# A change to a kernel

A Trainium2 kernel in raw Bass. Each change is traced through the code before it is run; then its result is given, and at the end why.

## The inputs

From the reference program:

~~~python
kernel_name = 'mk_gnn_preln_d2_gnn_r8_10aee3'
~~~

The reference program's inputs, by name, type and shape:

~~~text
x: float32 [6250, 160]
src: int32 [106250]
dst: int32 [106250]
edge_attr_4: float32 [106250, 4]
edge_attr_64: float32 [106250, 64]
node_vec1: float32 [6250, 1]
L0_gnn_lin1_ws: float32 [64, 64]
L0_gnn_lin1_wv: float32 [32, 32]
L0_gnn_fc_w1: float32 [64, 64]
L0_gnn_fc_w2: float32 [64, 224]
L0_gnn_sc_ws: float32 [64, 96]
L0_gnn_sc_wv: float32 [32, 32]
L0_gnn_lin2_ws: float32 [96, 96]
L0_gnn_lin2_wv: float32 [128, 32]
L1_gnn_Wm_ss: float32 [64, 64]
L1_gnn_Wm_vv: float32 [32, 64]
L1_gnn_Wm_sv: float32 [64, 32]
L1_gnn_Wm_vs: float32 [32, 32]
L1_gnn_Lm_s: float32 [64, 64]
L1_gnn_Lm_v: float32 [32, 32]
L1_gnn_Wu_ss: float32 [64, 64, 64]
L1_gnn_Wu_vv: float32 [32, 32, 64]
L1_gnn_Wu_sv: float32 [64, 32, 32]
L1_gnn_Wu_vs: float32 [32, 64, 32]
L1_gnn_Lu_s: float32 [64, 64]
L1_gnn_Lu_v: float32 [32, 32]
~~~

## The kernel

This version passes the check below. Parts that the changes do not touch are left out, as marked.

~~~python
from contextlib import ExitStack
import concourse.bass as bass
from concourse import mybir
F32 = mybir.dt.float32
BF16 = mybir.dt.bfloat16
I32 = mybir.dt.int32
ALU = mybir.AluOpType
ACT = mybir.ActivationFunctionType
AX = mybir.AxisListType
ds = bass.ds
TE = 125
S, V = 64, 32
C = S + 3 * V
W5 = 2 * S + 3 * V
MSG = 2 * S + 9 * V
PRE = S + V + 3 * V
G = 5
BT = 2 * G
PAIRS = BT // 2
WIN = 16
GWIN = 64
MAPS = 5
MSG_BANKS = 5
TABLES = G
CB = 5
HIDA, HIDB = 3 * TE, 2 * TE
NC = 2 * TE
# ... lines 28 to 31 left out
INV64, INV32, INV_SQRT2048 = 0.015625, 0.03125, 0.022097086912079608
def spread(ap, axis, n):
    ap = ap.unsqueeze(axis)
    shape = list(ap.shape)
    shape[axis] = n
    return ap.to_broadcast(shape)
# ... lines 38 to 40 left out
    def __init__(self, engine, sem, base=0):
        self.engine, self.sem, self.base, self.n = engine, sem, base, 0
# ... lines 43 to 47 left out
def build(nc, a):
    N = a["x"].shape[0]
    T = a["src_t"].shape[1]
# ... lines 51 to 58 left out
        h1=dram("h1_d", [N, C]), kept1=dram("kept1", [N, C]), scalars1_t=dram("scalars1_t", [S, N]),
# ... lines 60 to 62 left out
        parts_t=dram("parts_t", [96, 5, N], BF16),
    )
    with ExitStack() as top:
        def sb(ctx, name, shape, dt=F32):
            return ctx.enter_context(nc.sbuf_tensor(name, shape, dt))
        def ps(ctx, name, shape, dt=F32):
            return ctx.enter_context(nc.psum_tensor(name, shape, dt))
        def sems(prefix, names):
            return {n: top.enter_context(nc.semaphore(prefix + n)) for n in names.split()}
# ... lines 72 to 74 left out
        s["window"] = [top.enter_context(nc.semaphore(f"edge_window{t}")) for t in range(BT)]
# ... lines 76 to 79 left out
        ident = sb(top, "ident", [128, 128])
        ident_b = sb(top, "ident_b", [128, 128], BF16)
        zeros_b = sb(top, "zeros_b", [128, 512], BF16)
        with ExitStack() as edges:
# ... lines 84 to 117 left out
            with ExitStack() as layer:
                b = dict(
# ... lines 120 to 124 left out
                    turned=sb(layer, "turned_sb", [WIN * MAPS, 2, TE]), msg=sb(layer, "msg1", [TE, BT, C]),
# ... lines 126 to 133 left out
def setup_stage(nc, a, d, e, sems, ident, ident_b, n_pass, N, T, passes_max):
    q = sems("setup_", "iotas rows loaded chain found worst stored back")
    PG = T // BT
    with ExitStack() as ctx:
        def sb(name, shape, dt=F32):
            return ctx.enter_context(nc.sbuf_tensor(name, shape, dt))
        dst_i, rows_i, rows = sb("dst_i", [TE, T], I32), sb("rows_i", [PG, BT, TE], I32), sb("rows", [PG, BT, TE])
# ... lines 141 to 144 left out
        with nc.Block() as block:
            @block.sync
            def _(sp):
# ... lines 148 to 168 left out
            def _(pool):
# ... lines 170 to 175 left out
            def _(dve):
# ... lines 177 to 229 left out
def by_component(ap):
    return ap.rearrange("p b (c i) -> p b i c", i=3)
def node_blocks(ap):
    return ap.rearrange("(k b p) f -> p k b f", b=CB, p=TE)
def project_stage(nc, a, d, sb_in, ps_in, sems, ident, N):
    q = sems("proj_", "loaded0 loaded1 loaded2 weights stats aggr var std inv normed h turned h_t mm out stored0 stored1")
    BLOCKS, K = N // TE, N // (TE * CB)
    ROW = C + PRE
    with ExitStack() as ctx:
# ... lines 239 to 244 left out
        rows = sb_in(ctx, "rows_out", [TE, 2, CB, ROW])
        w_s, w_v = sb_in(ctx, "w_s0", [S, S + 96]), sb_in(ctx, "w_v0", [96, 192])
        node_w = sb_in(ctx, "node_w", [TE, N // TE])
        turned, out = ps_in(ctx, "turned", [128, 4, 512]), ps_in(ctx, "proj", [128, 4, 512])
        x_dram, table_dram, own_dram = node_blocks(a["x"]), node_blocks(d["table0"]), node_blocks(d["own0"])
        loaded, stored = [q["loaded0"], q["loaded1"], q["loaded2"]], [q["stored0"], q["stored1"]]
        def chunk_of(ap, k):
            return ap[:, k:k + 1, :, :].rearrange("p k b f -> p (k b) f")
        with nc.Block() as block:
            @block.sync
            def _(sp):
                def load(k):
                    sp.dma_start(x[:, k % 3, :, :], chunk_of(x_dram, k)).then_inc(loaded[k % 3], 16)
# ... lines 258 to 276 left out
            def _(dve):
# ... lines 278 to 301 left out
                dve.tensor_scalar(w_v[:, :], w_v[:, :], V ** -0.5, None, ALU.mult).then_inc(q["weights"], 1)
# ... lines 303 to 315 left out
            def _(act):
# ... lines 317 to 344 left out
            def _(pe):
                def turn(j):
                    pe.wait_ge(q["h"], j + 1)
                    pe.wait_ge(q["h_t"], j - 3 if j >= 3 else 0)
                    k, b = divmod(j, CB)
                    pe.transpose(turned[0:96, j % 4, 0:TE], h[:, k % 2, b, 0:96], ident[0:TE, 0:TE])
                    pe.transpose(turned[0:96, j % 4, TE:2 * TE], h[:, k % 2, b, S:C], ident[0:TE, 0:TE]) \
                        .then_inc(q["turned"], 1)
# ... lines 353 to 413 left out
def layer0_start(nc, a, d, sems, b, e):
    q = sems("w0_", "loaded scaled")
    cleared = sems("clear_", "cleared")["cleared"]
    with nc.Block() as block:
        @block.sync
        def _(sp):
# ... lines 420 to 424 left out
        def _(act):
# ... lines 426 to 428 left out
            N = d["h1"].shape[0]
# ... lines 430 to 432 left out
        def _(pool):
# ... lines 434 to 436 left out
        def _(dve):
# ... lines 438 to 447 left out
def layer0_pass(nc, a, d, s, e, b, T):
# ... lines 449 to 452 left out
    OUT_S, OUT_V = HIDA + 9, HIDA + 9 + GWIN
    part_cols = [(0, 2 * S)] + [(2 * S + 3 * V * i, 3 * V) for i in range(3)]
    with nc.Block() as block:
        @block.sync
        def _(sp):
            def load(k, part):
                lo, n = (0, HIDA) if part == 0 else (HIDA, HIDB)
                sp.dma_start(es[:, lo:lo + n], es_dram[:, ds((HIDA + HIDB) * k + lo, n)]) \
                    .then_inc(s["es_a"] if part == 0 else s["es_b"], 16)
# ... lines 462 to 472 left out
        def _(pool):
            gather_edges(pool, s, e, gathered, d["table0"], T, s["products"])
        @block.vector
        def _(dve):
# ... lines 477 to 519 left out
            def body(i, more):
                ch = Chain(dve, s["chain"], 4 * i + 1)
                fold_group(2 * i, 1, ch)
                products(i, 1)
                make_onehots(dve, ch, s, s["scattered"], e, hot, i, 1)
                products(i, 2)
                add_group(2 * i)
                products(i, 3)
                fold_group(2 * i + 1, 0, ch)
                products(i, 4)
                if more:
                    make_onehots(dve, ch, s, s["scattered"], e, hot, i + 1, 0)
                    products(i + 1, 0)
                add_group(2 * i + 1)
# ... lines 534 to 543 left out
        def _(act):
            act.sem_inc(s["evacuated"], 1)
            def hidden(n, part, w_before):
                lo, cols = (0, HIDA) if part == 0 else (HIDA, HIDB)
# ... lines 548 to 566 left out
        def _(pe):
            def hidden(n, part, load_sem, k, added):
                lo, cols = (0, HIDA) if part == 0 else (HIDA, HIDB)
# ... lines 570 to 573 left out
            def weights(p, hid_ready, freed):
# ... lines 575 to 588 left out
            def scatter(i, t, off):
                g, k = t // G, t % G
                pe.wait_ge(s["products"], BT * i + t + 1 + BT)
                for c, (col, m) in enumerate(part_cols):
                    mm = pe.matmul(acc[0:m, g, c, :, ds(off, WIN)], msg[:, t, col:col + m], hot[:, g, k, 1:5, :],
                                   start=False, stop=(k == G - 1), skip_group_check=True)
                mm.then_inc(s["scattered"], 1)
            def map_group(count, par, hid_act):
# ... lines 597 to 599 left out
                for c in range(3):
                    mm = pe.matmul(hm[V * c:V * c + V, OUT_V:OUT_V + GWIN], b["w_v"][:, :], b["sum_v"][:, par, c, :],
# ... lines 602 to 629 left out
def layer1_start(nc, sems, e, b, N):
    q = sems("w1_", "iotas")
    with ExitStack() as ctx:
        order = ctx.enter_context(nc.sbuf_tensor("order", [TE, TE], I32))
        number = ctx.enter_context(nc.sbuf_tensor("number", [TE, 1], I32))
        with nc.Block() as block:
            @block.gpsimd
            def _(pool):
# ... lines 638 to 640 left out
            def _(dve):
                dve.memset(e["pass_base"][:, :], -float(WIN))
                dve.wait_ge(q["iotas"], 2)
                dve.tensor_scalar(b["before"][:, :], order[:, :], 0.0, None, ALU.is_gt)
                dve.tensor_copy(b["spare"][:, :], number[:, :])
def layer1_pass(nc, a, d, s, e, b, T, N):
    BODIES = T // BT
    hot, same, window, turned, msg = b["hot"], b["same"], b["window"], b["turned"], b["msg"]
    turned_ps, msg_ps = b["turned_ps"], b["msg_ps"]
    src_rows_sem = [s["src_rows0"], s["src_rows1"]]
    rows = WIN * MAPS
    LAG = 2
    with nc.Block() as block:
        @block.sync
        def _(sp):
# ... lines 656 to 669 left out
            def body(i, more):
                load_sources(i, 1)
                load_windows(i, 0)
                if more:
                    load_sources(i + 1, 0)
                load_windows(i, 1)
# ... lines 676 to 681 left out
        def _(dve):
            chain = Chain(dve, s["based"])
            dve.sem_inc(s["turned"], BT)
# ... lines 685 to 710 left out
        def _(pe):
            def turn(i, t):
                g, k = t // G, t % G
                if k == 0:
                    pe.wait_ge(s["onehots"], 2 * i + g + 1)
                pe.wait_ge(s["turned_out"], BT * i + t + 1)
                pe.matmul(turned_ps[0:rows, t % 2, 0:TE], hot[:, g, k, :, :].rearrange("p n k -> p (n k)"),
                          same[:, g, k, :], start=True, stop=True).then_inc(s["turned"], 1)
# ... lines 719 to 732 left out
        def _(act):
# ... lines 734 to 751 left out
        def _(pool):
            for i in range(BODIES):
                for t in range(BT):
# ... lines 755 to 760 left out
                    elif i > 0:
                        pool.wait_ge(s["gathered"][t + TABLES], 16 * i)
# ... lines 763 to 767 left out
def middle_stage(nc, a, d, sb_in, ps_in, sems, ident, ident_b, agg_t, N):
    q = sems("mid_", "mark loaded0 loaded1 weights chain copied back pre sig gated var std normed h casts rests kept turned "
# ... lines 770 to 772 left out
    CN = CB * TE
    with ExitStack() as ctx:
# ... lines 775 to 781 left out
        kept, rest = sb_in(ctx, "kept", [TE, 2, CB, C]), sb_in(ctx, "rest", [TE, CB, C])
        parts = sb_in(ctx, "parts", [TE, 2, CB, 5, 3, V], BF16)
        parts_c = sb_in(ctx, "parts_c", [96, 2, 5, CN], BF16)
        hs_t, hv_t = sb_in(ctx, "hs_t", [S, 2, CN]), sb_in(ctx, "hv_t", [96, 2, TE])
        node_w, m_s, m_v = sb_in(ctx, "node_w1", [TE, N // TE]), sb_in(ctx, "m_s", [S, 224]), sb_in(ctx, "m_v", [96, 480])
        maps = sb_in(ctx, "maps", [TE, 2, MAPS * C])
        back, turned = ps_in(ctx, "back", [128, 512]), ps_in(ctx, "turned1", [128, 2, 4, TE + 3])
# ... lines 789 to 791 left out
        loaded, stored = [q["loaded0"], q["loaded1"]], [q["stored0"], q["stored1"]]
        def chunk_of(ap, k):
            return node_blocks(ap)[:, ds(k, 1), :, :].rearrange("p k b f -> p (k b) f")
        with nc.Block() as block:
            @block.sync
            def _(sp):
                sp.dma_start(node_w[:, :], a["node_t"]).then_inc(q["weights"], 16)
                sp.dma_start(m_s[:, :], a["m_s"]).then_inc(q["weights"], 16)
                sp.dma_start(m_v[:, :], a["m_v"]).then_inc(q["weights"], 16)
                def load(k, par):
                    sp.dma_start(x[:, par, :, :], chunk_of(a["x"], k)).then_inc(loaded[par], 16)
                    sp.dma_start(own[:, par, :, :], chunk_of(d["own0"], k)).then_inc(loaded[par], 16)
                def store(k, i, par):
                    sp.wait_ge(q["added"], CB * (2 * i + par + 1))
                    sp.wait_ge(q["parts"], CB * (2 * i + par + 1))
                    sp.wait_ge(q["h_t"], CB * (2 * i + par + 1))
                    sp.dma_start(chunk_of(d["h1"], k), h[:, par, :, :]).then_inc(stored[par], 16)
                    sp.dma_start(chunk_of(d["kept1"], k), kept[:, par, :, :]).then_inc(stored[par], 16)
                    sp.dma_start(d["scalars1_t"][:, ds(k * CN, CN)], hs_t[:, par, :]).then_inc(stored[par], 16)
                    sp.dma_start(d["parts_t"][:, :, ds(k * CN, CN)], parts_c[:, par, :, :]).then_inc(stored[par], 16)
# ... lines 812 to 820 left out
                for par in range(2):
                    sp.wait_ge(stored[par], 64 * BODIES)
            @block.gpsimd
            def _(pool):
                with pool.Fori(0, BODIES) as i:
                    for par in range(2):
                        pool.wait_ge(q["back"], BODY_BLOCKS * i)
                        pool.sem_inc(q["mark"], 1)
                        pool.tensor_copy(agg_c[:, par, :, :], agg_t[:, :, ds((2 * i + par) * CN, CN)]) \
                            .then_inc(q["copied"], 1)
                    for par in range(2):
                        c = 2 * i + par
                        pool.wait_ge(q["h"], c + 1)
                        pool.wait_ge(stored[par], 64 * i)
                        pool.sem_inc(q["mark"], 1)
                        pool.tensor_tensor(kept[:, par, :, :], x1[:, par, :, :], h[:, par, :, :], ALU.add) \
                            .then_inc(q["kept"], 1)
# ... lines 838 to 840 left out
                        for n in range(2):
                            pool.wait_ge(q["casts"], 3 * c + n + 1)
                            pool.wait_ge(q["rests"], 2 * c + n)
                            pool.sem_inc(q["mark"], 1)
# ... lines 845 to 847 left out
            def _(dve):
                dve.wait_ge(q["weights"], 48)
# ... lines 850 to 852 left out
                dve.tensor_scalar(m_v[:, 192:480], m_v[:, 192:480], INV_SQRT32, None, ALU.mult).then_inc(q["gated"], 1)
                with dve.Fori(0, BODIES) as i:
                    chain = Chain(dve, q["chain"], 16 * i)
                    for par in range(2):
                        c = 2 * i + par
                        dve.wait_ge(loaded[par], 32 * i + 32)
# ... lines 859 to 867 left out
                        dve.wait_ge(q["kept"], 2 * i)
                        vec = pre[:, :, 96:PRE].rearrange("p b (i c) -> p b i c", i=3)
# ... lines 870 to 873 left out
                        chain.step(dve.tensor_tensor(
                            x1[:, par, :, S:C].rearrange("p b (i c) -> p b i c", i=3), by_component(x[:, par, :, S:C]),
                            vec, ALU.add))
# ... lines 877 to 882 left out
                    for j in range(BODY_BLOCKS):
                        par, b, k = j // CB, j % CB, BODY_BLOCKS * i + j
                        if b == 0:
                            dve.wait_ge(stored[par], 64 * i)
                            dve.wait_ge(q["kept"], 2 * i + par + 1)
                        dve.wait_ge(q["turned_b"], k + 1)
                        dve.tensor_copy(parts_c[:, par, :, TE * b:TE * b + TE], turned_b[0:96, 0:5, 0:TE]) \
                            .then_inc(q["parts"], 1)
                        dve.wait_ge(q["lin"], k + 1)
                        dve.tensor_tensor(kept[:, par, b, :], kept[:, par, b, :], lin_b[0:TE, j % 2, 192:352], ALU.add)
# ... lines 893 to 897 left out
            def _(act):
                def turned_features(i, j):
                    par, b, k = j // CB, j % CB, BODY_BLOCKS * i + j
                    act.wait_ge(q["turned"], k + 1)
                    act.wait_ge(q["lin"], k - 1 if j >= 2 else BODY_BLOCKS * i)
                    act.activation(hs_t[:, par, TE * b:TE * b + TE], turned[0:S, j % 2, 0, 0:TE], ACT.Copy)
                    act.activation(hv_t[:, j % 2, :], turned[0:96, j % 2, 1, 0:TE], ACT.Copy).then_inc(q["h_t"], 1)
                with act.Fori(0, BODIES) as i:
                    for par in range(2):
# ... lines 907 to 913 left out
                        act.wait_ge(q["turned"], BODY_BLOCKS * i)
                        act.wait_ge(stored[par], 64 * i)
# ... lines 916 to 918 left out
                        by_part = parts[:, par, :, :, :, :].rearrange("p b g a c -> p (b g) a c")
                        h_g = h[:, par, :, :].rearrange("p b (g c) -> p (b g) c", c=V)
                        rest_g = rest[:, :, :].rearrange("p b (g c) -> p (b g) c", c=V)
                        for n in range(3):
                            act.wait_ge(q["rests"], 2 * c + n)
                            act.activation(by_part[:, :, n, :], h_g if n == 0 else rest_g, ACT.Copy) \
                            .then_inc(q["casts"], 1)
                    turned_features(i, 0)
                    for j in range(BODY_BLOCKS):
# ... lines 928 to 934 left out
                        act.activation(by_map[:, 0:5:4, 0:S], lin[:, 0:2 * S].rearrange("p (k f) -> p k f", k=2), ACT.Copy)
                        act.activation(maps[:, j % 2, C + S:C + S + 3 * (C + V)]
                                       .rearrange("p (k f) -> p k f", f=C + V)[:, :, 0:V],
                                       spread(lin[:, 2 * S:2 * S + V], 1, 3), ACT.Copy)
                        act.activation(by_map[:, 1:4, 0:S], lin[:, 160:352].rearrange("p (k f) -> p k f", k=3), ACT.Copy) \
# ... lines 940 to 942 left out
                        act.dma_start(d["maps1"][ds(k * TE, TE), :, :].rearrange("p k f -> p (k f)"), maps[:, j % 2, :]) \
# ... lines 944 to 947 left out
            def _(pe):
                pe.wait_ge(q["gated"], 1)
                def transposes(i, j):
# ... lines 951 to 953 left out
                    pe.transpose(turned[0:96, j % 2, 1, 0:TE], h[:, par, b, S:C], ident[0:TE, 0:TE])
                    pe.transpose(turned[0:S, j % 2, 0, 0:TE], h[:, par, b, 0:S], ident[0:TE, 0:TE]) \
                        .then_inc(q["turned"], 1)
                    pe.wait_ge(q["parts"], k)
                    for g in range(5):
                        mm = pe.transpose(turned_b[0:96, g, 0:TE],
                                          parts[:, par, b, g, :, :].rearrange("p a c -> p (a c)"),
                                          ident_b[0:TE, 0:TE])
                    mm.then_inc(q["turned_b"], 1)
                def products(i, j):
# ... lines 964 to 966 left out
                    pe.wait_ge(q["mapped"], k - 1 if j >= 2 else BODY_BLOCKS * i)
                    hs, hv = hs_t[:, par, TE * b:TE * b + TE], hv_t[:, j % 2, :]
                    for out, left, right in (
                            (lin_a[0:TE, j % 2, 0:160], hs, m_s[:, 0:160]),
                            (lin_b[0:TE, j % 2, 192:256], hs, m_s[:, 160:224]),
                            (lin_a[0:TE, j % 2, 160:352], hv, m_v[:, 0:192]),
                            (lin_b[0:TE, j % 2, 0:192], hv, m_v[:, 192:384]),
                            (lin_b[0:TE, j % 2, 256:352], hv, m_v[:, 384:480])):
                        mm = pe.matmul(out, left, right, start=True, stop=True)
                    mm.then_inc(q["lin"], 1)
                with pe.Fori(0, BODIES) as i:
                    for j in range(BODY_BLOCKS):
                        par, b, k = j // CB, j % CB, BODY_BLOCKS * i + j
                        if b == 0:
                            pe.wait_ge(q["copied"], 2 * i + par + 1)
                        pe.wait_ge(q["pre"], k)
                        for part in range(2):
                            mm = pe.transpose(back[0:TE, 96 * part:96 * part + 96],
                                              agg_c[:, par, part, TE * b:TE * b + TE], ident[0:96, 0:96])
                        mm.then_inc(q["back"], 1)
                    transposes(i, 0)
                    for j in range(BODY_BLOCKS):
                        if j + 1 < BODY_BLOCKS:
# ... lines 990 to 1068 stand in the diff
            def _(pool):
                for part in range(3):
                    pool.iota(sel_i[V * part:V * part + V, :], [[-2, 16], [-1, 2], [0, 64]], base=0,
                              channel_multiplier=1).then_inc(q["iotas"], 1)
                pool.wait_ge(q["scaled"], 1)
                for part in range(3):
# ... lines 1075 to 1197 stand in the diff
                dve.tensor_scalar(sel_s[:, :, :].rearrange("p c n -> p (c n)"), sel_i[:, :], 0.0, None, ALU.is_equal) \
                    .then_inc(q["scaled"], 1)
                dve.wait_ge(q["iotas"], 6)
                dve.tensor_scalar(sel_v[:, :, :].rearrange("p c n -> p (c n)"), sel_i[:, 0:8 * 128], 0.0, None,
# ... lines 1202 to 1252 stand in the diff
    from concourse.bass_utils import run_bass_kernel_spmd
    arrays = layout({k: np.asarray(v) for k, v in inputs.items()})
    nc = bacc.Bacc("TRN2", target_bir_lowering=False, num_devices=1)
    aps = {}
    for name, value in arrays.items():
        aps[name] = nc.dram_tensor("in_" + name, value.shape, mybir.dt.from_np(value.dtype), kind="ExternalInput").ap()
    aps["out"] = nc.dram_tensor("out", arrays["x"].shape, F32, kind="ExternalOutput").ap()
    build(nc, aps)
    r = run_bass_kernel_spmd(nc, [{"in_" + k: v for k, v in arrays.items()}], core_ids=[0])
    return r.results[0]["out"]
def layout(g):
    import numpy as np
    E, N = g["src"].shape[0], g["x"].shape[0]
    T = E // TE
    def f(shape):
        return np.zeros(shape, np.float32)
    def diagonal(*blocks):
        k, m = blocks[0].shape
        out = f((3 * k, 3 * m * len(blocks)))
        for n, w in enumerate(blocks):
            for i in range(3):
                out[k * i:k * i + k, m * (3 * n + i):m * (3 * n + i) + m] = w
        return out
# ... lines 1276 to 1283 left out
    lin2_s[:V], lin2_s[S:] = g["L0_gnn_lin2_ws"][S:], g["L0_gnn_lin2_ws"][:S]
    arrays = {
# ... lines 1286 to 1289 left out
        "node_t": g["node_vec1"].reshape(N // TE, TE).T,
# ... lines 1291 to 1298 left out
        "wu_sv": g["L1_gnn_Wu_sv"].transpose(0, 2, 1).reshape(S, V * V),
        "wu_vs": g["L1_gnn_Wu_vs"].transpose(1, 2, 0).reshape(S, V * V),
    }
    return {k: np.ascontiguousarray(v) for k, v in arrays.items()}
~~~

## The check

Each version is built for the chip and then run in the instruction-level simulator with its race detector on. The run must end, and the outputs must be finite and agree with the reference within bounds. A version can fail by a data race, a semaphore race, a deadlock, NaN or inf, wrong values, a read of memory that it has not written, or a refusal by the build. The simulator fills memory that was never written with NaN and refuses most reads of bytes that still belong to an earlier tile.

## Change 1, to the kernel above

~~~diff
--- before.py
+++ after.py
@@ -990,79 +990,72 @@
                             transposes(i, j + 1)
                         products(i, j)
 def update_stage(nc, a, d, sb_in, ps_in, sems, zeros_b, ident, N):
-    q = sems("upd_", "mark pe_mark loaded0 loaded1 weights iotas scaled chain a_wide turned a_t m rep prod "
-                     "pair_done total_t total terms halved reduced summed out stored0 stored1")
-    CHUNKS, PAIR = N // NC, 2 * NC
-    SS_OPS, VV_OPS = 16, 12
-    OPS = SS_OPS + VV_OPS
-    TERMS_AT, REDUCE_AT = ((0, 2, 4, 6, 8, 10), (16, 17, 19, 20, 22, 23)), ((7, 11, 14), (21, 25, 27))
+    q = sems("upd_", "loaded0 loaded1 weights iotas scaled chain a_wide turned a_t m rep prod done total_t total terms "
+                     "halved quartered reduced summed out stored0 stored1")
+    NB, SS_OPS, VV_OPS = 4, 32, 24
+    NC, OPS = NB * TE, SS_OPS + VV_OPS
+    CHUNKS = -(-N // NC)
+    PERIOD = OPS // NB
+    TERMS_AT, REDUCE_AT, MATRICES_AT = (0, 2, 3, 5, 6, 8), (7, 10, 13), (10, 12)
+    TURN_AT, TOTAL_AT, CLOSE_AT = (34, 37, 40, 43), 3, 5
     with ExitStack() as ctx:
         w_ss, w_vv = sb_in(ctx, "w_ss", [128, 32, S]), sb_in(ctx, "w_vv", [128, 8, S])
-        w_sv, w_vs = sb_in(ctx, "w_sv", [S, V * V]), sb_in(ctx, "w_vs", [S, V * V])
+        w_sv, w_vs = sb_in(ctx, "w_sv", [S, V * V]), sb_in(ctx, "w_vs", [2 * S, V * V])
         sel_i = sb_in(ctx, "sel_i", [96, 16 * 128], I32)
         sel_s, sel_v = sb_in(ctx, "sel_s", [96, 16, 128], BF16), sb_in(ctx, "sel_v", [96, 8, 128], BF16)
         parts = sb_in(ctx, "parts_in", [96, 2, 5, NC], BF16)
-        h_node, kept = sb_in(ctx, "h_node", [TE, 2, 2, C]), sb_in(ctx, "kept_in", [TE, 2, 2, C])
+        h_node, kept = sb_in(ctx, "h_node", [TE, 2, NB, C]), sb_in(ctx, "kept_in", [TE, 2, NB, C])
         hs_t = sb_in(ctx, "hs_t_in", [S, 2, NC])
         a_s = sb_in(ctx, "a_s", [128, 2, NC])
         a_v = sb_in(ctx, "a_v", [128, 2, 3, NC])
-        sums = sb_in(ctx, "sums_in", [TE, 2, TABLES, 2, C])
-        a_wide = sb_in(ctx, "a_wide", [TE, 2, 2, 2 * S + 12 * V])
-        prod = sb_in(ctx, "prod", [128, 3, 2, NC])
+        sums = sb_in(ctx, "sums_in", [TE, 2, TABLES, NB, C])
+        a_wide = sb_in(ctx, "a_wide", [TE, NB, 2 * S + 12 * V])
+        prod = sb_in(ctx, "prod", [128, 3, NC])
         terms = sb_in(ctx, "terms", [TE, 3, V, 2, V])
-        half = sb_in(ctx, "half", [TE, 3 * V, V])
+        half, quarter = sb_in(ctx, "half", [TE, V, V]), sb_in(ctx, "quarter", [TE, 3, V, V // 2])
         total_t = sb_in(ctx, "total_t", [S, NC])
-        vec = sb_in(ctx, "vec", [TE, 2, 96])
-        result = sb_in(ctx, "result", [TE, 2, 2, C])
+        vec = sb_in(ctx, "vec", [TE, NB, 96])
+        result = sb_in(ctx, "result", [TE, 2, NB, C])
         m_ps = ps_in(ctx, "m_ps", [128, 2, V * V])
         rep = ps_in(ctx, "rep", [128, 2, 512])
         total, turned = ps_in(ctx, "total", [128, 512]), ps_in(ctx, "turned2", [128, 512])
         loaded, stored = [q["loaded0"], q["loaded1"]], [q["stored0"], q["stored1"]]
         LOADS = 16 * (4 + TABLES)
-        def turn(c, par):
-            return c // 2 if isinstance(c, int) else (c - par) // 2
+        def blocks(c):
+            return min(NB, (N - NC * c) // TE)
+        def cols(c):
+            return slice(NC * c, NC * c + TE * blocks(c))
         def rows(ap, c):
-            return ap.rearrange("(k b p) f -> p k b f", b=2, p=TE)[:, ds(c, 1), :, :] \
-                .rearrange("p k b f -> p (k b) f")
-        def chunks(engine, body):
-            with engine.Fori(0, CHUNKS // 2) as i:
-                body(2 * i, 0, (2 * i + 1, 1))
-                body(2 * i + 1, 1, (2 * i + 2, 0))
-            body(CHUNKS - 1, 0, None)
-        def source(o):
-            if o < SS_OPS:
-                plane, first = o // 8, 2 * (o % 8)
-                return plane, sel_s, first, None, w_ss, 2 * o
-            i, first = divmod(o - SS_OPS, 4)
-            return 2 + i, sel_v, 2 * first, i, w_vv, 2 * first
+            return ap[cols(c), :].rearrange("(b p) f -> p b f", p=TE)
+        def all_loaded(engine, c):
+            engine.wait_ge(loaded[c % 2], LOADS * (c // 2) + LOADS)
+        def source(h):
+            if h < SS_OPS:
+                return h // 16, sel_s[:, h % 16, :], None, w_ss[:, h, :]
+            i, k = divmod(h - SS_OPS, 8)
+            return 2 + i, sel_v[:, k, :], i, w_vv[:, k, :]
         with nc.Block() as block:
             @block.sync
             def _(sp):
                 sp.dma_start(w_ss[:, :, :], a["wu_ss"].rearrange("(c j) v w -> (j v) c w", j=2)).then_inc(q["weights"], 16)
                 sp.dma_start(w_vv[:, :, :], a["wu_vv"].rearrange("(c j) v w -> (j v) c w", j=4)).then_inc(q["weights"], 16)
                 sp.dma_start(w_sv[:, :], a["wu_sv"]).then_inc(q["weights"], 16)
-                sp.dma_start(w_vs[:, :], a["wu_vs"]).then_inc(q["weights"], 16)
-                def load(c, par):
-                    sp.dma_start(parts[:, par, :, :], d["parts_t"][:, :, ds(c * NC, NC)]).then_inc(loaded[par], 16)
-                    sp.dma_start(h_node[:, par, :, :], rows(d["h1"], c)).then_inc(loaded[par], 16)
+                sp.dma_start(w_vs[S:2 * S, :], a["wu_vs"]).then_inc(q["weights"], 16)
+                def load(c):
+                    par, n, done = c % 2, blocks(c), loaded[c % 2]
+                    sp.dma_start(parts[:, par, :, 0:TE * n], d["parts_t"][:, :, cols(c)]).then_inc(done, 16)
+                    sp.dma_start(h_node[:, par, 0:n, :], rows(d["h1"], c)).then_inc(done, 16)
                     for k in range(TABLES):
-                        sp.dma_start(sums[:, par, k, :, :], rows(d["sums1"][k][0:N, :], c)).then_inc(loaded[par], 16)
-                    sp.dma_start(kept[:, par, :, :], rows(d["kept1"], c)).then_inc(loaded[par], 16)
-                    sp.dma_start(hs_t[:, par, :], d["scalars1_t"][:, ds(c * NC, NC)]).then_inc(loaded[par], 16)
-                def store(c, par):
+                        sp.dma_start(sums[:, par, k, 0:n, :], rows(d["sums1"][k], c)).then_inc(done, 16)
+                    sp.dma_start(kept[:, par, 0:n, :], rows(d["kept1"], c)).then_inc(done, 16)
+                    sp.dma_start(hs_t[:, par, 0:TE * n], d["scalars1_t"][:, cols(c)]).then_inc(done, 16)
+                load(0)
+                load(1)
+                for c in range(CHUNKS):
                     sp.wait_ge(q["out"], c + 1)
-                    sp.dma_start(rows(a["out"], c), result[:, par, :, :]).then_inc(stored[par], 16)
-                load(0, 0)
-                load(1, 1)
-                if CHUNKS > 3:
-                    with sp.Fori(0, CHUNKS // 2 - 1) as i:
-                        for par in range(2):
-                            store(2 * i + par, par)
-                            load(2 * i + 2 + par, par)
-                store(CHUNKS - 3, 0)
-                load(CHUNKS - 1, 0)
-                store(CHUNKS - 2, 1)
-                store(CHUNKS - 1, 0)
+                    sp.dma_start(rows(a["out"], c), result[:, c % 2, 0:blocks(c), :]).then_inc(stored[c % 2], 16)
+                    if c + 2 < CHUNKS:
+                        load(c + 2)
                 sp.wait_ge(stored[0], 16 * (CHUNKS - CHUNKS // 2))
                 sp.wait_ge(stored[1], 16 * (CHUNKS // 2))
             @block.gpsimd
@@ -1075,123 +1068,134 @@
                     pool.iota(sel_i[V * part:V * part + V, 0:8 * 128], [[-4, 8], [-1, 4], [0, 32]], base=0,
                               channel_multiplier=1).then_inc(q["iotas"], 1)
                 pool.wait_ge(q["iotas"], 6)
-                def halve(c, blk):
-                    for i in range(3):
-                        n = 6 * c + 3 * blk + i
-                        pool.wait_ge(q["terms"], n + 1)
-                        pool.wait_ge(q["reduced"], n + 1)
-                        pool.sem_inc(q["mark"], 1)
-                        pool.tensor_tensor(half[:, V * i:V * i + V, :], terms[:, i, :, 0, :], terms[:, i, :, 1, :],
-                                           ALU.add).then_inc(q["halved"], 1)
-                def add_tables(c, par):
-                    pool.wait_ge(loaded[par], LOADS * turn(c, par) + LOADS)
+                def halve(n, i):
+                    k = 3 * n + i
+                    pool.wait_ge(q["terms"], k + 1)
+                    pool.wait_ge(q["quartered"], k)
+                    pool.tensor_tensor(half[:, :, :], terms[:, i, :, 0, :], terms[:, i, :, 1, :], ALU.add) \
+                        .then_inc(q["halved"], 1)
+                    pool.wait_ge(q["halved"], k + 1)
+                    if n > 0:
+                        pool.wait_ge(q["reduced"], k - 2)
+                    pool.tensor_tensor(quarter[:, i, :, :], half[:, :, 0:V // 2], half[:, :, V // 2:V], ALU.add) \
+                        .then_inc(q["quartered"], 1)
+                def add_tables(c):
+                    par, n = c % 2, blocks(c)
+                    all_loaded(pool, c)
                     for k in range(1, TABLES):
                         pool.wait_ge(q["chain"], (TABLES - 1) * c + k - 1)
-                        pool.sem_inc(q["mark"], 1)
-                        pool.tensor_tensor(sums[:, par, 0, :, :], sums[:, par, 0, :, :], sums[:, par, k, :, :], ALU.add) \
-                            .then_inc(q["chain"], 1)
-                def chunk(c, par, following):
-                    halve(c, 0)
-                    if following:
-                        add_tables(*following)
-                    halve(c, 1)
-                pool.sem_inc(q["halved"], 3)
-                add_tables(0, 0)
-                chunks(pool, chunk)
+                        pool.tensor_tensor(sums[:, par, 0, 0:n, :], sums[:, par, 0, 0:n, :], sums[:, par, k, 0:n, :],
+                                           ALU.add).then_inc(q["chain"], 1)
+                add_tables(0)
+                for c in range(CHUNKS):
+                    for b in range(blocks(c)):
+                        for i in range(3):
+                            halve(NB * c + b, i)
+                        if b == 1 and c + 1 < CHUNKS:
+                            add_tables(c + 1)
             @block.scalar
             def _(act):
-                def copies(c, par):
+                def widen(c):
+                    par, n = c % 2, blocks(c)
                     act.wait_ge(q["chain"], (TABLES - 1) * (c + 1))
-                    act.activation(a_wide[:, par, :, 0:2 * S].rearrange("p b (r f) -> p b r f", r=2),
-                                   spread(sums[:, par, 0, :, 0:S], 2, 2), ACT.Copy)
-                    for blk in range(2):
+                    act.wait_ge(q["turned"], 4 * c)
+                    act.activation(a_wide[:, 0:n, 0:2 * S].rearrange("p b (r f) -> p b r f", r=2),
+                                   spread(sums[:, par, 0, 0:n, 0:S], 2, 2), ACT.Copy)
+                    for b in range(n):
                         last = act.activation(
-                            a_wide[:, par, blk, 2 * S:].rearrange("p (i r f) -> p i r f", i=3, r=4),
-                            spread(sums[:, par, 0, blk, S:C].rearrange("p (i f) -> p i f", i=3), 2, 4), ACT.Copy)
+                            a_wide[:, b, 2 * S:].rearrange("p (i r f) -> p i r f", i=3, r=4),
+                            spread(sums[:, par, 0, b, S:C].rearrange("p (i f) -> p i f", i=3), 2, 4), ACT.Copy)
                     last.then_inc(q["a_wide"], 1)
-                    act.wait_ge(q["turned"], 2 * c + 1)
-                    act.activation(a_s[:, par, :], turned[:, 0:NC], ACT.Copy)
-                    act.activation(a_v[:, par, 0, :], turned[:, NC:2 * NC], ACT.Copy).then_inc(q["a_t"], 1)
-                    act.wait_ge(q["turned"], 2 * c + 2)
-                    act.activation(a_v[:, par, 1:3, :], turned[:, 0:2 * NC].rearrange("p (k n) -> p k n", k=2),
-                                   ACT.Copy).then_inc(q["a_t"], 1)
-                def chunk(c, par, following):
-                    if following:
-                        act.wait_ge(q["out"], c)
-                        copies(*following)
-                    act.wait_ge(q["pair_done"], OPS * (c + 1))
-                    act.activation(total_t[:, :], total[0:S, 0:NC], ACT.Copy).then_inc(q["total_t"], 1)
-                copies(0, 0)
-                chunks(act, chunk)
+                def turned_sums(c, r):
+                    par, n = c % 2, TE * blocks(c)
+                    act.wait_ge(q["turned"], 4 * c + r + 1)
+                    act.activation(a_s[:, par, 0:n] if r == 0 else a_v[:, par, r - 1, 0:n], turned[:, 0:n], ACT.Copy) \
+                        .then_inc(q["a_t"], 1)
+                def total_rows(c):
+                    act.wait_ge(q["done"], OPS * (c + 1))
+                    act.wait_ge(q["total"], c)
+                    act.activation(total_t[:, 0:TE * blocks(c)], total[0:S, 0:TE * blocks(c)], ACT.Copy) \
+                        .then_inc(q["total_t"], 1)
+                widen(0)
+                for r in range(4):
+                    turned_sums(0, r)
+                for c in range(CHUNKS):
+                    if c + 1 < CHUNKS:
+                        act.wait_ge(q["done"], OPS * c)
+                        widen(c + 1)
+                        for r in range(4):
+                            turned_sums(c + 1, r)
+                    total_rows(c)
             @block.tensor
             def _(pe):
                 pe.wait_ge(q["scaled"], 6)
-                def matrices(c, par, blk, piece):
+                def matrices(n, piece):
+                    c, b = divmod(n, NB)
                     if piece == 0:
-                        pe.wait_ge(q["terms"], 6 * c + 3 * blk)
-                    n, f = piece // 2, 512 * (piece % 2)
-                    left, right = ((hs_t[:, par], w_sv), (a_s[0:S, par], w_vs))[n]
-                    mm = pe.matmul(m_ps[0:TE, n, f:f + 512], left[:, TE * blk:TE * blk + TE], right[:, f:f + 512],
-                                   start=True, stop=True)
-                    if piece == 3:
+                        pe.wait_ge(q["terms"], 3 * n)
+                        pe.wait_ge(q["a_t"], 4 * c + 1)
+                    f, nodes = 512 * piece, slice(TE * b, TE * b + TE)
+                    for k, left, right in ((0, hs_t[:, c % 2, nodes], w_sv[:, f:f + 512]),
+                                           (1, a_s[S:2 * S, c % 2, nodes], w_vs[S:2 * S, f:f + 512])):
+                        mm = pe.matmul(m_ps[0:TE, k, f:f + 512], left, right, start=True, stop=True)
+                    if piece == 1:
                         mm.then_inc(q["m"], 1)
-                def turn_sums(c, par, pair):
-                    if pair == 0:
-                        pe.wait_ge(loaded[par], LOADS * turn(c, par) + LOADS)
+                def turn_sums(c, r):
+                    if r == 0:
+                        all_loaded(pe, c)
                         pe.wait_ge(q["a_wide"], c + 1)
-                    pe.wait_ge(q["a_t"], 2 * c + pair)
-                    for k in range(2):
-                        for blk in range(2):
-                            first = 128 * (2 * pair + k)
-                            mm = pe.transpose(turned[:, NC * k + TE * blk:NC * k + TE * blk + TE],
-                                              a_wide[:, par, blk, first:first + 128], ident[0:TE, 0:TE])
+                        if c >= 2:
+                            pe.wait_ge(q["summed"], c - 1)
+                    pe.wait_ge(q["a_t"], 4 * c + r)
+                    for b in range(blocks(c)):
+                        mm = pe.transpose(turned[:, TE * b:TE * b + TE], a_wide[:, b, 128 * r:128 * r + 128],
+                                          ident[0:TE, 0:TE])
                     mm.then_inc(q["turned"], 1)
-                def copy_rows(c, par, o):
-                    plane, sel, first, _, _, _ = source(o)
-                    pe.wait_ge(q["prod"], OPS * c + o - 1 if o >= 2 else OPS * c)
-                    for t in range(2):
-                        mm = pe.matmul(rep[:, o % 2, NC * t:NC * t + NC], sel[:, first + t, :], parts[:, par, plane, :],
-                                       start=True, stop=True)
-                    mm.then_inc(q["rep"], 1)
-                def contract(c, o):
-                    _, _, _, _, weight, first = source(o)
-                    pe.wait_ge(q["prod"], OPS * c + o + 1)
-                    for t in range(2):
-                        mm = pe.matmul(total[0:S, 0:NC], weight[:, first + t, :], prod[:, o % 3, t, :],
-                                       start=(o == 0 and t == 0), stop=(o == OPS - 1 and t == 1))
-                    mm.then_inc(q["pair_done"], 1)
-                def chunk(c, par, following):
-                    pe.wait_ge(q["summed"], c)
-                    for o in range(OPS):
-                        contract(c, o)
-                        if o + 2 < OPS:
-                            copy_rows(c, par, o + 2)
-                        if 11 <= o < 15:
-                            matrices(c, par, 1, o - 11)
-                        if following:
-                            if o in (16, 18):
-                                turn_sums(*following, (o - 16) // 2)
-                            if o == OPS - 4:
-                                pe.wait_ge(q["a_t"], 2 * c + 3)
-                            if o >= OPS - 4:
-                                matrices(*following, 0, o - OPS + 4)
-                    if following:
-                        copy_rows(*following, 0)
-                        copy_rows(*following, 1)
+                def copy_rows(g):
+                    c, h = divmod(g, OPS)
+                    if c >= CHUNKS:
+                        return
+                    plane, sel, _, _ = source(h)
+                    n = TE * blocks(c)
+                    if g >= 2:
+                        pe.wait_ge(q["prod"], g - 1)
+                    pe.matmul(rep[:, g % 2, 0:n], sel, parts[:, c % 2, plane, 0:n], start=True, stop=True) \
+                        .then_inc(q["rep"], 1)
+                def contract(g):
+                    c, h = divmod(g, OPS)
+                    _, _, _, weight = source(h)
+                    n = TE * blocks(c)
+                    if h == 0:
+                        pe.wait_ge(q["total_t"], c)
+                    pe.wait_ge(q["prod"], g + 1)
+                    pe.matmul(total[0:S, 0:n], weight, prod[:, g % 3, 0:n], start=(h == 0), stop=(h == OPS - 1)) \
+                        .then_inc(q["done"], 1)
+                def turn_total(c):
                     pe.wait_ge(q["total_t"], c + 1)
-                    pe.sem_inc(q["pe_mark"], 1)
-                    for blk in range(2):
-                        mm = pe.transpose(total[0:TE, NC + 6 + S * blk:NC + 6 + S * blk + S],
-                                          total_t[:, TE * blk:TE * blk + TE], ident[0:S, 0:S])
+                    pe.wait_ge(q["a_t"], 4 * min(c + 2, CHUNKS))
+                    for b in range(blocks(c)):
+                        mm = pe.transpose(turned[0:TE, S * b:S * b + S], total_t[:, TE * b:TE * b + TE], ident[0:S, 0:S])
                     mm.then_inc(q["total"], 1)
-                for pair in range(2):
-                    turn_sums(0, 0, pair)
-                pe.wait_ge(q["a_t"], 1)
-                for piece in range(4):
-                    matrices(0, 0, 0, piece)
-                copy_rows(0, 0, 0)
-                copy_rows(0, 0, 1)
-                chunks(pe, chunk)
+                for r in range(4):
+                    turn_sums(0, r)
+                for piece in range(2):
+                    matrices(0, piece)
+                copy_rows(0)
+                copy_rows(1)
+                for c in range(CHUNKS):
+                    for h in range(OPS):
+                        contract(OPS * c + h)
+                        copy_rows(OPS * c + h + 2)
+                        if h == TOTAL_AT and c > 0:
+                            turn_total(c - 1)
+                        b, at = divmod(h, PERIOD)
+                        if at in MATRICES_AT:
+                            following = NB * c + b + 1 if b + 1 < blocks(c) else NB * (c + 1)
+                            if (b + 1 < blocks(c) or b == NB - 1) and following * TE < N:
+                                matrices(following, MATRICES_AT.index(at))
+                        if h in TURN_AT and c + 1 < CHUNKS:
+                            turn_sums(c + 1, TURN_AT.index(h))
+                turn_total(CHUNKS - 1)
             @block.vector
             def _(dve):
                 dve.wait_ge(q["iotas"], 3)
@@ -1202,51 +1206,60 @@
                                   ALU.is_equal).then_inc(q["scaled"], 1)
                 dve.wait_ge(q["weights"], 64)
                 for w, k in ((w_ss[:, :, :], INV64), (w_vv[:, :, :], INV_SQRT3 * INV32),
-                             (w_sv[:, :], INV_SQRT2048), (w_vs[:, :], INV_SQRT2048)):
+                             (w_sv[:, :], INV_SQRT2048), (w_vs[S:2 * S, :], INV_SQRT2048)):
                     dve.tensor_scalar(w, w, k, None, ALU.mult).then_inc(q["scaled"], 1)
-                def vector_terms(c, par, blk, piece):
-                    i, n = divmod(piece, 2)
+                def vector_terms(n, piece):
+                    c, b = divmod(n, NB)
+                    i, k = divmod(piece, 2)
                     if piece == 0:
-                        dve.wait_ge(q["m"], 2 * c + blk + 1)
-                    dve.wait_ge(q["halved"], 6 * c + 3 * blk + i + 1)
-                    source_i = (sums[:, par, 0] if n == 0 else h_node[:, par])[:, blk, S + V * i:S + V * i + V]
-                    ins = dve.tensor_tensor(terms[:, i, :, n, :], m_ps[0:TE, n, :].rearrange("p (w v) -> p w v", v=V),
+                        dve.wait_ge(q["m"], n + 1)
+                    if k == 0 and n > 0:
+                        dve.wait_ge(q["halved"], 3 * n + i - 2)
+                    source_i = (sums[:, c % 2, 0] if k == 0 else h_node[:, c % 2])[:, b, S + V * i:S + V * i + V]
+                    ins = dve.tensor_tensor(terms[:, i, :, k, :], m_ps[0:TE, k, :].rearrange("p (w v) -> p w v", v=V),
                                             spread(source_i, 1, V), ALU.mult)
-                    if n == 1:
+                    if k == 1:
                         ins.then_inc(q["terms"], 1)
-                def reduce(c, blk, i):
-                    dve.wait_ge(q["halved"], 6 * c + 3 * blk + i + 4)
-                    dve.tensor_reduce(vec[:, blk, V * i:V * i + V], half[:, V * i:V * i + V, :], AX.X, ALU.add) \
+                def reduce(n, i):
+                    dve.wait_ge(q["quartered"], 3 * n + i + 1)
+                    dve.tensor_reduce(vec[:, n % NB, V * i:V * i + V], quarter[:, i, :, :], AX.X, ALU.add) \
                         .then_inc(q["reduced"], 1)
-                def product(c, par, o):
-                    i = source(o)[3]
-                    dve.wait_ge(q["rep"], OPS * c + o + 1)
-                    dve.wait_ge(q["pair_done"], OPS * c + o - 2 if o >= 3 else OPS * c)
-                    other = a_s[:, par, :] if i is None else a_v[:, par, i, :]
-                    dve.tensor_tensor(prod[:, o % 3, :, :], rep[:, o % 2, 0:2 * NC].rearrange("p (t n) -> p t n", t=2),
-                                      spread(other, 1, 2), ALU.mult).then_inc(q["prod"], 1)
-                def chunk(c, par, following):
-                    dve.wait_ge(loaded[par], LOADS * turn(c, par) + LOADS)
-                    dve.wait_ge(q["a_t"], 2 * c + 2)
-                    for o in range(OPS):
-                        product(c, par, o)
-                        for blk in range(2):
-                            if o in TERMS_AT[blk]:
-                                vector_terms(c, par, blk, TERMS_AT[blk].index(o))
-                            if o in REDUCE_AT[blk]:
-                                reduce(c, blk, REDUCE_AT[blk].index(o))
+                def product(g):
+                    c, h = divmod(g, OPS)
+                    _, _, i, _ = source(h)
+                    n = TE * blocks(c)
+                    if h == 0:
+                        all_loaded(dve, c)
+                        dve.wait_ge(q["a_t"], 4 * c + 4)
+                    dve.wait_ge(q["rep"], g + 1)
+                    if g >= 3:
+                        dve.wait_ge(q["done"], g - 2)
+                    other = a_s[:, c % 2, 0:n] if i is None else a_v[:, c % 2, i, 0:n]
+                    dve.tensor_tensor(prod[:, g % 3, 0:n], rep[:, g % 2, 0:n], other, ALU.mult).then_inc(q["prod"], 1)
+                def close(c):
+                    par, n = c % 2, blocks(c)
                     dve.wait_ge(q["total"], c + 1)
-                    dve.wait_ge(stored[par], 16 * turn(c, par))
-                    dve.tensor_tensor(result[:, par, :, 0:S], kept[:, par, :, 0:S],
-                                      total[0:TE, NC + 6:NC + 6 + 2 * S].rearrange("p (b f) -> p b f", b=2), ALU.add) \
+                    dve.wait_ge(stored[par], 16 * (c // 2))
+                    dve.tensor_tensor(result[:, par, 0:n, 0:S], kept[:, par, 0:n, 0:S],
+                                      turned[0:TE, 0:S * n].rearrange("p (b f) -> p b f", b=n), ALU.add) \
                         .then_inc(q["summed"], 1)
-                    dve.wait_ge(q["reduced"], 6 * c + 9)
-                    dve.tensor_tensor(by_component(result[:, par, :, S:C]),
-                                      kept[:, par, :, S:C].rearrange("p b (i c) -> p b i c", i=3),
-                                      vec[:, :, :].rearrange("p b (i c) -> p b i c", i=3), ALU.add) \
+                    dve.wait_ge(q["reduced"], min(3 * NB * (c + 1), 3 * N // TE))
+                    dve.tensor_tensor(by_component(result[:, par, 0:n, S:C]),
+                                      kept[:, par, 0:n, S:C].rearrange("p b (i c) -> p b i c", i=3),
+                                      vec[:, 0:n, :].rearrange("p b (i c) -> p b i c", i=3), ALU.add) \
                         .then_inc(q["out"], 1)
-                dve.sem_inc(q["reduced"], 3)
-                chunks(dve, chunk)
+                for c in range(CHUNKS):
+                    for h in range(OPS):
+                        product(OPS * c + h)
+                        if h == CLOSE_AT and c > 0:
+                            close(c - 1)
+                        b, at = divmod(h, PERIOD)
+                        if b < blocks(c):
+                            if at in TERMS_AT:
+                                vector_terms(NB * c + b, TERMS_AT.index(at))
+                            if at in REDUCE_AT:
+                                reduce(NB * c + b, REDUCE_AT.index(at))
+                close(CHUNKS - 1)
 def kernel(**inputs):
     import numpy as np
     import concourse.bacc as bacc
~~~

### Trace

1. The diff by hunk, all in `update_stage`.
 - Semaphores: `mark`, `pe_mark` and `pair_done` leave; `done` and `quartered` arrive. Local `NC` becomes 500, `OPS` 56, `PERIOD` 14, and `CHUNKS` is rounded up.
 - Buffers: four blocks per chunk; `prod` is [128,3,500], `a_wide` and `vec` have a single copy, `half` shrinks, `quarter` is new, `w_vs` has 128 partitions with the upper half used.
 - sync: loads and stores by `cols(c)`, Python-unrolled. gpsimd: two-step halving and `add_tables`.
 - scalar: `widen`, `turned_sums`, `total_rows`. tensor: one matmul per half-op, totals transposed into `turned`. vector: single products, terms, reductions, `close` one chunk late.

2. Space. PSUM: `m_ps` takes 4 banks, `rep` 2, `total` 1, `turned` 1, so 8 as before. SBUF bytes per partition: weights 18432, selectors 14336, `parts` 10000, `h_node`+`kept` 10240, `hs_t`+`a_s`+`a_v` 20000, `sums` 25600, `a_wide` 8192, `prod` 6000, `terms` 24576, `half`+`quarter` 10240, `total_t`+`vec`+`result` 8656. The sum is 156272, against about 212992 usable. The visible outer buffers (`ident`, `ident_b`, `zeros_b`) add 1792. Callers' other allocations are left out, but about 53 KiB remains.

3. Chunk shapes. The old loop needed an odd N/250, so N = 250·odd. For N = 1250, `CHUNKS` = 3 and blocks are 4, 4, 2; 500 columns fit a 512-column bank. Does the short last chunk read unwritten columns? Each read uses `0:n`, `0:TE * n` or `blocks(c)`, matching the loads. `following * TE < N` and `b + 1 < blocks(c)` stop matrices at n = 9, and `if b < blocks(c)` stops terms there. Closed.

4. Index algebra. Old op o, t becomes h = 2o+t: the plane was o//8 and is h//16; the selector was 2(o%8)+t and is h%16; the weight was 2o+t and is h. For the vector part, `divmod(h - SS_OPS, 8)` gives the same i and k. Accumulation starts at h=0 and stops at h=55 in bank `total`, with no other group there.

5. `w_vs` on partitions 64–127. The writer is `w_vs[S:2 * S, :]`, scaled by the vector op on the same rows, and `weights` ≥ 64 covers all four DMAs. The other operand is `a_s[S:2 * S, ...]`. Is that the same data as rows 0–63? `a_wide[:, 0:n, 0:2 * S]` holds two copies of the scalar sums and r=0 transposes 128 columns, so it is. Both operands start at partition 64, which the Trainium skill's tensor engine page allows for a row tile. The PSUM page also bars two row tiles from writing one bank at once: k=0 writes banks 0/1 of `m_ps` and k=1 banks 2/3, so they never share.

6. Loads. Nine DMAs give 144 = `LOADS`. `load(c + 2)` follows `out` ≥ c+1, which follows chunk c's loads in full, so no partial count is ambiguous. Readers of chunk c's slots: `parts` by `copy_rows` up to g=56c+55, whose product precedes `close(c)`; `hs_t` by matrices, waited through `m`; `h_node` and `sums` by terms, waited through `reduced`; `sums` also by `add_tables` and `widen`, ahead of those terms through `chain` and `a_t`; `kept` by `close` itself. Stores: `close(c+2)` waits `stored` for chunk c before `out` permits the next store. The final totals for 3 chunks are 32 and 16, correct.

7. Product ring. `copy_rows(g)` waits `prod` ≥ g−1, so product g−2 has freed `rep[g % 2]`. `product(g)` waits `done` ≥ g−2, so contraction g−3 has freed `prod[g % 3]`. `contract(g)` waits `prod` ≥ g+1. For g=56: copying after `contract(54)` waits 55 and reads chunk 1's `parts`; `all_loaded(pe, 1)` ran at h=34. There is no cycle.

8. Matrices and terms. `matrices(n)` waits `terms` ≥ 3n, so all terms of n−1 are done with `m_ps`. Those terms end at offset 8; matrices come at 10 and 12, terms(n) at 0 of the next period. For n=4: h=52 and 54 of chunk 0, waiting `a_t` ≥ 5; `turn_sums(1, 0)` was at h=34. The wait for n=4 is `terms` ≥ 12, from block 3 at h=50. Closed.

9. Halving. `halve(n,i)`, k=3n+i, waits `terms` ≥ k+1 and `quartered` ≥ k before rewriting `half`; it then waits its own `halved` before reading `half`. `quarter[i]` is rewritten after `reduced` ≥ k−2, the reduction (n−1,i). Terms are rewritten after `halved` ≥ 3n+i−2, that of (n−1,i). Reductions at 7, 10, 13 need pieces 1, 3, 5 from offsets 2, 5, 8. Is there a cycle through `add_tables(c + 1)`? It waits for load(c+1), needing `out` ≥ c, from `close(c-1)` at h=5 of chunk c, ahead of any reduction gpsimd is then holding up. No cycle.

10. `a_wide`, `a_s`, `a_v`. `widen(c)` waits `turned` ≥ 4c, so the single `a_wide` is free. In trip c scalar waits `done` ≥ 56c before writing slot (c+1)%2, last used by chunk c−1; matrices of c−1 are earlier in PE program order, and matmuls complete in that order. `sums` is complete by `chain` ≥ 4(c+1); vector's terms inherit this through `a_t` ≥ 4c+4.

11. Bank `turned` is shared by sums, totals and `close`. Could `turn_total(c-1)`, at h=3 of chunk c, overwrite unread sums? It waits `a_t` ≥ 4(c+1), all evacuated. `turn_sums(c+1,0)` at h=34 waits `summed` ≥ c, so `close(c-1)` has read. For the last chunk, `turn_total(CHUNKS - 1)` has no direct `summed` wait after `close(CHUNKS-2)`. It waits `total_t` ≥ CHUNKS, hence `done` ≥ 56·CHUNKS, hence products issued after that close on vector; the Trainium skill calls that queue strict FIFO, and a held DRAIN empties the pipe between operations. Also `contract(h >= 9)` cannot pass without those products, whose own completion follows the close's. It closes.

12. `total` and `total_t`. `contract` at h=0 waits `total_t` ≥ c, so scalar has read the bank. `total_rows(c)` waits `total` ≥ c before rewriting `total_t`. Deadlock trial, chunk 1: scalar needs `turned_sums(1,0..3)` (PE h=34–43 of chunk 0), then `done` ≥ 56, then gives `total_t`=1; PE `contract(56)` goes on, `turn_total(0)` at h=3 sets `total`=1, and vector's close at h=5 takes it. Products 56–61 need only copies already issued (up to g=61 at h=3). No cycle.

13. `vec`: chunk c+1 writes slot 0 at h=7, after `close(c)` at h=5 on the same engine; `close` waits `reduced` ≥ 12(c+1), and finally 30 = 3·1250/125. `result` and `out` are guarded by `stored`.

14. Removed marks: nothing printed waits on `mark` or `pe_mark` in this stage, and the real waits beside them have replacements. Operands stay legal: gpsimd touches no PSUM, and each vector op has at most one PSUM input.

15. Forecast: no fault found on the printed lines. The riskiest new access is the last `turn_total` into `turned`, closed by `pe.wait_ge(q["total_t"], c + 1)` through `done` and `prod`. Remaining risk lies in the unseen outer SBUF allocations and the detector's view of that indirect order.

Verdict before the run: it passes the check (chance of passing: 83 in 100).

### Result

The version failed with a data race.

~~~text
RaceCondition: Single-core race (core 0)
WRITE(vec) without proper synchronization with prior op READ(vec) which is DVE instruction #4509, but this WRITE is only synchronized with DVE instructions through #4507.
Prior Instruction I-18046 : DVE TensorTensor wait:S[upd_reduced]>=12 out=[dt.float32@result_set+64:[[1280, 125], [160, 4], [1, 3], [3, 32]]] in=[dt.float32@kept_in_set+64:[[1280, 125], [160, 4], [1, 96]], dt.float32@vec_set:[[384, 125], [1, 384]]] op=AluOpType.add  update:S[upd_out]++1
Current Instruction I-18057 : DVE TensorReduce wait:S[upd_quartered]>=13 out=[dt.float32@vec_set:[[384, 125], [1, 32]]] in=[dt.float32@quarter_set:[[1536, 125], [16, 32], [1, 16]]] op=AluOpType.add axis=AxisListType.X  update:S[upd_reduced]++1
~~~

## Trying a fix

The message sets instruction #4509, the vector part of `close(0)`, which reads all 384 floats of `vec` per partition and raises `upd_out`, against the `tensor_reduce` waiting for `quartered` ≥ 13. That is `reduce(4, 0)`: 3·4+0+1 = 13, slot 4 % 4 = 0. It overwrites slot 0 at h=7 of chunk 1, two trips after the close at h=5. Its ordering on earlier vector work comes through pool and PE and stops at #4507, before the close. Step 13 relied on the shared engine, but queue order alone is no completion. The single-copy `vec` with the delayed `close` set this off. A repair must make each chunk's first reduction wait for `out` of the preceding close. Slots 1 to 3 follow that wait in the queue. No other printed ring lacks its wait.

~~~diff
--- before.py
+++ after.py
@@ -1222,4 +1222,6 @@
                         ins.then_inc(q["terms"], 1)
                 def reduce(n, i):
+                    if i == 0 and n > 0 and n % NB == 0:
+                        dve.wait_ge(q["out"], n // NB)
                     dve.wait_ge(q["quartered"], 3 * n + i + 1)
                     dve.tensor_reduce(vec[:, n % NB, V * i:V * i + V], quarter[:, i, :, :], AX.X, ALU.add) \
~~~

For n = 4(c+1) the wait asks `out` ≥ c+1, exactly the increment of `close(c)`, issued at h=5 before the reduction at h=7. That increment follows the read of `vec`, so the overwrite is ordered, and the wait depends on nothing later in the vector queue, so it adds no cycle. No memory or count changes. The remaining risk is a second fault hidden behind this first report, such as the shared bank `turned` or numerical bounds. Chance of passing: 87 in 100.

The patched version passed the check.

The run confirms that the added wait on `out` clears the reported race and that no second fault stood behind it; the patched version was not run on a chip. It cures the fault and gives up only the freedom to start that reduction before the close completes. "A repair must make each chunk's first reduction wait" is too strong: chunk 0 has no close before it, and a second copy of `vec` is another place to mend.

## Why change 1 failed

The deciding rule is the message's: order on the Vector queue alone does not count as completion.

The single copy of `vec` is not new, for the old kernel had `vec = sb_in(ctx, "vec", [TE, 2, 96])`. There the close ended a chunk and the next first reduction came at o=7, whose `rep` wait reached back to product 5 of the new chunk, issued after the close. Only the delayed close is new.

On a chip harm is unlikely, not run: the Trainium skill's tensor engine page gives the Vector queue as strict FIFO, and its vector page gives a measured stale read-after-write that one intervening op removed; here two products and two terms intervene. That measured case is a read after a write, while this one is a write after a read.

The trace in hindsight. Step 13 went wrong: "chunk c+1 writes slot 0 at h=7, after `close(c)` at h=5 on the same engine". It took issue order on the vector queue as completion and followed no semaphore. Counting `copy_rows`' `prod` ≥ g−1 at g=63 gives 62, so only products through 61 are known done, and 61 precedes the close. At h=8, `product(64)` would have reached product 62, which follows the close.

Step 11 leaned on strict FIFO and "a held DRAIN"; the vector page says that the DRAIN is no fence for read-after-write. Its conclusion still stands by its other ground: `done` ≥ 56·CHUNKS needs products that complete after that close, and the patched version passed with that access unchanged. Step 15 therefore named the wrong access as riskiest. The SBUF sum of 156272 recounts correctly.

To carry over. When a change moves a reader of a single-copy buffer closer to the next writer on the same Vector queue, count which completions the writer's waits actually imply, and compare that instruction with the reader's place in the queue.
